# A change to a kernel

A Trainium2 kernel in raw Bass. Each change is traced through the code before it is run; then its result is given, and at the end why.

## The inputs

From the reference program:

~~~python
kernel_name = 'mk_conv_preact_d2_conv_nhwc256_313a43'
~~~

The reference program's inputs, by name, type and shape:

~~~text
x: float32 [4, 128, 128, 256]
L0_conv_ln_g: float32 [256]
L0_conv_ln_b: float32 [256]
L0_conv_in_proj_w: float32 [1024, 256]
L0_conv_conv_w: float32 [512, 4]
L0_conv_conv_b: float32 [512]
L0_conv_x_proj_w: float32 [48, 512]
L0_conv_dt_proj_w: float32 [512, 16]
L0_conv_dt_proj_b: float32 [512]
L0_conv_A_log: float32 [512, 16]
L0_conv_D: float32 [512]
L0_conv_out_proj_w: float32 [256, 512]
L0_conv_proj_w: float32 [256, 256]
L0_conv_proj_b: float32 [256]
L0_conv_skip_scale: float32 [1]
L1_conv_wg: float32 [3, 3, 256]
L1_conv_wg1: float32 [3, 3, 256]
L1_conv_g_gamma: float32 [256]
L1_conv_g_beta: float32 [256]
L1_conv_g_mean: float32 [256]
L1_conv_g_var: float32 [256]
L1_conv_g1_gamma: float32 [256]
L1_conv_g1_beta: float32 [256]
L1_conv_g1_mean: float32 [256]
L1_conv_g1_var: float32 [256]
L1_conv_out_gamma: float32 [256]
L1_conv_out_beta: float32 [256]
L1_conv_out_mean: float32 [256]
L1_conv_out_var: float32 [256]
~~~

## The kernel

This version passes the check below. Parts that the changes do not touch are left out, as marked.

~~~python
import numpy as np
import concourse.bass as bass
from concourse import mybir
from contextlib import ExitStack
F32 = mybir.dt.float32
BF16 = mybir.dt.bfloat16
U8 = mybir.dt.uint8
ALU = mybir.AluOpType
ACT = mybir.ActivationFunctionType
P = 128
T = 512
LEAD = 2
GN_EPS0, LN_EPS = 1e-5, 1e-5
GROUPS = 32
SERIES_BELOW = 2.0 ** -6
class Signal:
    def __init__(self, sem, per):
        self.sem, self.per = sem, per
    def of(self, t, k):
        return t * self.per + (LEAD * self.per + k)
def token_mixer(nc, a, debug=False):
    x = a["x"]
    B, H, W, C = x.shape
    L = H * W
    NCH = L // T
    Q = T // P
    KC = C // P
    DI = a["in_proj_wT"].shape[1] // 2
    KD = DI // P
    N = a["A_log"].shape[1]
    R = a["dt_proj_wT"].shape[0]
    DT0 = 3 * 2 * N
    TAPS = a["conv_w"].shape[1]
    HALO = TAPS - 1
# ... lines 35 to 38 left out
    with ctx:
        def sb(name, shape, dt=F32):
            return ctx.enter_context(nc.sbuf_tensor(name, shape, dt))
        def signal(name, per):
            s = Signal(ctx.enter_context(nc.semaphore(name)), per)
            signals.append(s)
            return s
        def sem(name):
            return ctx.enter_context(nc.semaphore(name))
# ... lines 48 to 55 left out
        in_w = sb("in_w", [P, KC, 2 * DI])
# ... lines 57 to 97 left out
        with (
# ... lines 99 to 104 left out
            nc.psum_tensor("stat_psum", [P, 2, 512], F32) as stat_psum,
# ... lines 106 to 114 left out
        ):
# ... lines 116 to 128 left out
            def _(dve):
                nc.vector.memset(zeros[:], 0.0)
                nc.vector.memset(minus_half[:], -0.5).then_inc(const_ready, 1)
                for b in range(B):
# ... lines 133 to 148 left out
                    nc.vector.tensor_tensor(stat_diff[:], stat_mv[:, 0, :], stat_mean[:], ALU.subtract).then_inc(stat_step, 1)
                    dve.wait_ge(stat_step, done + 3)
                    nc.vector.tensor_tensor(stat_diff[:], stat_diff[:], stat_diff[:], ALU.mult).then_inc(stat_step, 1)
                    dve.wait_ge(stat_step, done + 4)
                    nc.vector.tensor_tensor(stat_diff[:], stat_diff[:], stat_mv[:, 1, :], ALU.add).then_inc(stat_step, 1)
# ... lines 154 to 156 left out
                    nc.vector.tensor_scalar(stat_rstd[:], stat_psum[:, 1, 0:GROUPS], GN_EPS0, None, ALU.add).then_inc(stat_step, 1)
                    dve.wait_ge(stat_pow, b + 1)
                    nc.vector.tensor_copy(gn_scale[:, b, :], stat_rstd[:])
                    nc.vector.scalar_tensor_tensor(gn_shift[:, b, :], stat_mean[:], -1.0, stat_rstd[:],
                                                   ALU.mult, ALU.mult).then_inc(stat_step, 1)
# ... lines 162 to 178 left out
            def _(act):
                act.wait_ge(loaded, 16 * len(loads))
                nc.scalar.activation(decay[:], a_log[:], ACT.Exp).then_inc(act_ready, 1)
# ... lines 182 to 190 left out
def mixer_layer(nc, a, ctx, env):
    (B, L, NCH, Q, KC, C, DI, KD, N, R, DT0, TAPS, HALO, x_tok, x1_dram) = (
        env[k] for k in "B L NCH Q KC C DI KD N R DT0 TAPS HALO x_tok x1_dram".split())
    (ident, select, in_w, xp_w, dt_w, out_w, proj_w, conv_w, conv_b, dt_b, skip_D, decay, ln_g, ln_b,
     proj_b, skip_ident, zeros, minus_half, gn_scale, gn_shift, x1_mv) = (
        env[k] for k in ("ident select in_w xp_w dt_w out_w proj_w conv_w conv_b dt_b skip_D decay ln_g ln_b "
                         "proj_b skip_ident zeros minus_half gn_scale gn_shift x1_mv").split())
    def sb(name, shape, dt=F32):
        return ctx.enter_context(nc.sbuf_tensor(name, shape, dt))
    signals = []
    def signal(name, per):
        s = Signal(ctx.enter_context(nc.semaphore(name)), per)
        signals.append(s)
        return s
    xt = sb("xt", [P, Q, C])
    gy = sb("gy", [P, Q, C])
    gn_now = sb("gn_now", [P, 2, 32])
    eps = sb("eps", [P, Q])
    held = sb("held", [P, 2])
    bn1 = sb("bn1", [P, Q, 6])
    mv1 = sb("mv1", [P, Q, 2])
# ... lines 212 to 218 stand in the diff
    large = sb("large", [P, KD, T], U8)
    delta = sb("delta", [P, 2, KD, T])
    du = sb("du", [P, 2, KD, T])
    dtT = sb("dtT", [P, T])
    bc_high = sb("bc_high", [DT0, T], BF16)
    bc_mid = bc_high
    bc_rest = dtT[0:DT0, :]
    bc3 = sb("bc3", [DT0, 2, T], BF16)
    dA = sb("dA", [P, 2, KD, T + 1])
    hh = sb("hh", [P, 2, KD, T + 1])
    hc = sb("hc", [P, 2, KD, T])
    carry = sb("carry", [P, N, KD])
    xr = sb("xr", [P, Q, C])
    z2 = sb("z2", [P, Q, C])
    bn2 = sb("bn2", [P, Q, 6])
    mv2 = sb("mv2", [P, Q, 2])
    rstd2 = sb("rstd2", [P, Q])
    z2T = sb("z2T", [P, KC, T])
    x1 = sb("x1", [P, KC, T])
    x1_bn = sb("x1_bn", [P, 2 * NCH, 6])
    x1_batch = sb("x1_batch", [P, 2])
    y_ps = ctx.enter_context(nc.psum_tensor("y_ps", [P, KD, T], F32))
    B_ps = ctx.enter_context(nc.psum_tensor("B_ps", [P, T], F32))
    C_ps = ctx.enter_context(nc.psum_tensor("C_ps", [P, T], F32))
    G = ctx.enter_context(nc.psum_tensor("G", [P, 2, T], F32))
# ... lines 244 to 247 left out
    ln1_mv = signal("ln1_mv", 1)
    ln1_eps = signal("ln1_eps", 1)
    ln1_rstd = signal("ln1_rstd", 1)
# ... lines 251 to 259 stand in the diff
    dt_evac = signal("dt_evac", 1)
    bc_split = signal("bc_split", 1)
    bc_step = signal("bc_step", 3)
# ... lines 263 to 274 stand in the diff
    carry_zeroed = signal("carry_zeroed", 1)
    B_ready = signal("B_ready", N)
    C_ready = signal("C_ready", N)
    dBu_done = signal("dBu_done", N)
    scan_done = signal("scan_done", N)
# ... lines 280 to 287 stand in the diff
    ln2_rstd = signal("ln2_rstd", 1)
    ln2_norm = signal("ln2_norm", 1)
    z2_T = signal("z2_T", 1)
# ... lines 291 to 293 left out
    x1_evac = signal("x1_evac", 2)
    x1_stored = signal("x1_stored", 16)
    x1_stats = signal("x1_stats", 1)
# ... lines 297 to 302 stand in the diff
            t0 = b * NCH
            front(b, 0, t0, 0, alone=True)
            period(b, 0, t0, 0, has_back=False, has_front=True)
            with eng.Fori(0, NCH // 2 - 1) as i:
                period(b, i * 2 + 1, t0 + i * 2 + 1, 1, has_back=True, has_front=True)
                period(b, i * 2 + 2, t0 + i * 2 + 2, 0, has_back=True, has_front=True)
            period(b, NCH - 1, t0 + NCH - 1, 1, has_back=True, has_front=False)
            back(b, NCH - 1, t0 + NCH - 1, 1)
    def wait(eng, sig, t, k):
        eng.wait_ge(sig.sem, sig.of(t, k))
    @block.sync
    def _(sp):
        for s in signals:
            sp.sem_inc(s.sem, LEAD * s.per)
        def front(b, j, t, par, alone=False):
            wait(sp, gn_scaled, t - 1, 1)
            sp.dma_start(xt[:], x_tok[b, bass.ds(j * T, T), :].rearrange("(q p) c -> p q c", p=P)
# ... lines 320 to 335 left out
        def back(b, j, t, par):
            load_residual(b, j, t)
            store(b, j, t)
# ... lines 339 to 341 left out
    def _(pool):
# ... lines 343 to 345 left out
        def rstd(t, mv, out, got_mv, eps_added, done):
            wait(pool, got_mv, t, 1)
            nc.gpsimd.tensor_tensor(out[:], mv[:, :, 1], eps[:], ALU.add).then_inc(eps_added.sem, 1)
            wait(pool, eps_added, t, 1)
            nc.gpsimd.tensor_tensor(out[:], out[:], minus_half[:, 0:Q], ALU.pow).then_inc(done.sem, 1)
        def groups(tile):
            return tile[:].rearrange("p q (g c) -> p q g c", g=GROUPS)
        def per_group(tile):
            return tile.unsqueeze(3).broadcast_to([P, Q, GROUPS, C // GROUPS])
        def front_norm(b, t):
            wait(pool, x_loaded, t, 16)
            wait(pool, xn_T, t - 1, 1)
            nc.gpsimd.tensor_tensor(groups(gy), groups(xt), per_group(gn_now[:, 0:1]),
                                    ALU.mult).then_inc(gn_scaled.sem, 1)
# ... lines 360 to 394 stand in the diff
        act.wait_ge(zeroed, 1)
# ... lines 396 to 402 stand in the diff
                wait(act, scan_done, t - 1, N - 1 + n)
            for m in range(KD):
                last = nc.scalar.activation(dA[:, buf, m, 1:T + 1], delta[:, par, m], ACT.Exp,
                                            scale=decay[:, m, n:n + 1])
            last.then_inc(dA_ready.sem, 1)
            if n >= 2:
                wait(act, hC_done, t, n - 1)
                wait(act, carry_saved, t, n - 1)
            else:
                wait(act, hC_done, t - 1, N - 1 + n)
                wait(act, carry_saved, t - 1, N - 1 + n)
            nc.scalar.copy(hh[:, buf, :, 0], carry[:, n, :]).then_inc(carry_loaded.sem, 1)
            if n:
                save_carry(t, n - 1)
        def save_carry(t, n):
            wait(act, scan_done, t, n + 1)
            wait(act, carry_loaded, t, n + 1)
            nc.scalar.copy(carry[:, n, :], hh[:, n % 2, :, T]).then_inc(carry_saved.sem, 1)
        def front_xn(t, par):
            wait(act, xn_T, t, 1)
            for k in range(KC):
                nc.scalar.activation(xnT[:, par, k], G[:, k], ACT.Identity, bias=ln_b[:, k:k + 1],
# ... lines 425 to 449 stand in the diff
            nc.scalar.copy(dtT[DT0:DT0 + R, :], G[DT0:DT0 + R, 0]).then_inc(dt_evac.sem, 1)
            nc.scalar.copy(bc3[0:2 * N, par], G[0:2 * N, 0])
            nc.scalar.copy(bc_high[:], G[0:DT0, 0]).then_inc(bc_split.sem, 1)
        def front_dt(t, par, m0, m1):
            for m in range(m0, m1):
                wait(act, dtp_mm, t, m + 1)
# ... lines 456 to 468 stand in the diff
                nc.scalar.activation(z2T[:, k], G[:, k], ACT.Identity, bias=ln_b[:, k:k + 1],
                                     scale=ln_g[:, k:k + 1]).then_inc(z2_evac.sem, 1)
        def back_x1(t):
            wait(act, x1_stored, t - 1, 16)
            wait(act, x1_stats, t - 1, 1)
            for k in range(KC):
                wait(act, x1_mm, t, k + 1)
                nc.scalar.activation(x1[:, k], G[:, k], ACT.Identity, bias=proj_b[:, k:k + 1]
                                     ).then_inc(x1_evac.sem, 1)
        def front(b, j, t, par, alone=False):
            wait(act, carry_saved, t - 1, N)
            nc.scalar.copy(carry[:].rearrange("p n k -> p (n k)"), zeros[:]).then_inc(carry_zeroed.sem, 1)
# ... lines 481 to 524 stand in the diff
                wait(dve, hC_done, t, n - 1)
            else:
                wait(dve, carry_saved, t - 1, N - 1 + n)
# ... lines 528 to 539 stand in the diff
                wait(dve, y_acc, t, n - 1)
            else:
                wait(dve, y_acc, t - 1, N - 1 + n)
            nc.vector.tensor_tensor(hc[:, buf], hh[:, buf, :, 1:T + 1],
                                    C_ps[:].unsqueeze(1).broadcast_to([P, KD, T]), ALU.mult).then_inc(hC_done.sem, 1)
        def hold():
            nc.vector.memset(held[:, 0:1], 0.0)
        def moments(t, src, bn, mv, stats, got_mv):
            for q in range(Q):
                last = nc.vector.bn_stats(bn[:, q, :], src(q))
            last.then_inc(stats.sem, 1)
            wait(dve, stats, t, 1)
            hold()
            for q in range(Q):
                last = nc.vector.bn_aggr(mv[:, q, :], bn[:, q, :])
            last.then_inc(got_mv.sem, 1)
        def front_moments(t):
            wait(dve, gn_done, t, 1)
            moments(t, lambda q: gy[:, q, :], bn1, mv1, ln1_stats, ln1_mv)
        def front_norm(t):
            wait(dve, ln1_rstd, t, 1)
            for q in range(Q):
# ... lines 562 to 576 stand in the diff
            wait(dve, bc_split, t, 1)
            nc.vector.tensor_tensor(bc_rest, G[0:DT0, 0], bc_high[:], ALU.subtract).then_inc(bc_step.sem, 1)
            wait(dve, bc_step, t, 1)
            nc.vector.tensor_copy(bc_mid[:], bc_rest).then_inc(bc_step.sem, 1)
            nc.vector.tensor_copy(bc3[2 * N:4 * N, par], dtT[2 * N:4 * N, :])
# ... lines 582 to 609 stand in the diff
            for k in range(KC):
                last = nc.vector.bn_stats(x1_bn[:, bass.ds(j * 2 + k, 1), :], x1[:, k])
            last.then_inc(x1_stats.sem, 1)
# ... lines 613 to 644 stand in the diff
            wait(dve, x1_stats, t, 1)
            hold()
            nc.vector.bn_aggr(x1_batch[:], x1_bn[:].rearrange("p n s -> p (n s)")).then_inc(x1_total, 1)
            dve.wait_ge(x1_total, b * 2 + 1)
            nc.vector.tensor_copy(x1_mv[:, :, bass.ds(b, 1)], x1_batch[:].unsqueeze(2)).then_inc(x1_total, 1)
            dve.wait_ge(x1_total, b * 2 + 2)
        batch(dve, front, period, back)
    @block.tensor
    def _(pe):
        def spread_B(t, par, n):
            if n == 0:
                wait(pe, bc_step, t, 3)
            wait(pe, dBu_done, t, n)
            nc.tensor.matmul(B_ps[:], select[:, n, :], bc3[:, par], start=True, stop=True).then_inc(B_ready.sem, 1)
# ... lines 659 to 661 left out
        def add_y(t, n):
            if n == 0:
                wait(pe, y_evac, t - 1, KD)
            wait(pe, hC_done, t, n + 1)
# ... lines 666 to 702 stand in the diff
                if m >= 2:
# ... lines 704 to 717 stand in the diff
                    last = nc.tensor.matmul(o, xs[:, par, m, q * P:(q + 1) * P], out_w[:, m, :],
                                            start=(m == 0), stop=(m == KD - 1))
                    for k in range(KC if m == 0 else 0):
                        nc.tensor.matmul(G[:, q // 2, (q % 2) * C + k * P:(q % 2) * C + (k + 1) * P],
# ... lines 722 to 731 stand in the diff
            last.then_inc(z2_T.sem, 1)
        def back_proj(t, k0, k1):
            if k0 == 0:
                wait(pe, z2_evac, t, 2)
                wait(pe, xr_loaded, t, 16)
            for k in range(k0, k1):
                for c in range(KC):
                    last = nc.tensor.matmul(G[:, k], proj_w[:, c, bass.ds(k, P, KC)], z2T[:, c],
                                            start=(c == 0), stop=(c == KC - 1))
                    for q in range(Q if c == 0 else 0):
                        nc.tensor.matmul(G[:, k, q * P:(q + 1) * P], xr[:, q, bass.ds(k, P, KC)], ident[:],
                                         start=False, stop=False, skip_group_check=True)
# ... lines 744 to 782 stand in the diff
K_STEPS, DT, BN_EPS, GN_EPS1 = 5, 0.2, 1e-3, 1e-5
ROWS = 4
def diffusion_layer(nc, a, ctx, ident, minus_half, x1_mv, B, H, W, C):
    KC = C // P
    NR = H // ROWS
    M = ROWS * W
    assert W == P and M == T and KC == 2 and NR % 2 == 0 and NR >= 6
# ... lines 790 to 792 left out
    def sb(name, shape, dt=F32):
        return ctx.enter_context(nc.sbuf_tensor(name, shape, dt))
    signals = []
    def signal(name, per):
        s = Signal(ctx.enter_context(nc.semaphore(name)), per)
        signals.append(s)
        return s
    def wait(eng, sig, t, k):
        eng.wait_ge(sig.sem, sig.of(t, k))
# ... lines 802 to 814 left out
    with (
        nc.psum_tensor("g2_psum", [P, 2, 512], F32) as g2_psum,
# ... lines 817 to 821 left out
    ):
# ... lines 823 to 827 left out
        def _(dve):
# ... lines 829 to 833 left out
            nc.vector.tensor_scalar(bn_s[:], bn_in[:, :, 3, :], BN_EPS, None, ALU.add).then_inc(c_step, 1)
            dve.wait_ge(c_pow, 1)
            nc.vector.tensor_tensor(bn_s[:], bn_s[:], bn_in[:, :, 0, :], ALU.mult).then_inc(c_step, 1)
            dve.wait_ge(c_step, 2)
            nc.vector.tensor_tensor(bn_b[:], bn_in[:, :, 2, :], bn_s[:], ALU.mult).then_inc(c_step, 1)
            dve.wait_ge(c_step, 3)
            nc.vector.tensor_tensor(bn_b[:], bn_in[:, :, 1, :], bn_b[:], ALU.subtract).then_inc(c_step, 1)
# ... lines 841 to 846 left out
            nc.vector.tensor_tensor(g2_var[:], x1_mv[:, 0, :], g2_mean[:], ALU.subtract).then_inc(c_step, 1)
            dve.wait_ge(c_step, 6)
            nc.vector.tensor_tensor(g2_var[:], g2_var[:], g2_var[:], ALU.mult).then_inc(c_step, 1)
            dve.wait_ge(c_step, 7)
            nc.vector.tensor_tensor(g2_var[:], g2_var[:], x1_mv[:, 1, :], ALU.add).then_inc(c_step, 1)
            dve.wait_ge(c_mean, 2)
            nc.vector.tensor_scalar(g2_scale[:], g2_psum[:, 1, 0:B], GN_EPS1, None, ALU.add).then_inc(c_step, 1)
# ... lines 854 to 862 left out
        def _(pool):
            half = minus_half[:, 0:3 * KC].rearrange("p (a k) -> p a k", k=KC)
            pool.wait_ge(c_step, 1)
            nc.gpsimd.tensor_tensor(bn_s[:], bn_s[:], half, ALU.pow).then_inc(c_pow, 1)
# ... lines 867 to 960 left out
        def prep(b, r, u, par, top=False, bottom=False):
# ... lines 962 to 980 left out
        def period(b, r, u, par, finishes, prepares, bottom=False):
# ... lines 982 to 988 left out
    def _(act):
        def norm(b, u, par):
            scale, bias = g2_now[:, 0:1], g2_now[:, 1:2]
# ... lines 992 to 1004 left out
        def squares(u):
            wait(act, sob, u, 4)
            nc.scalar.activation(flat(gy[:]), flat(gy[:]), ACT.Square, scale=0.5)
            nc.scalar.activation(flat(gx[:]), flat(gx[:]), ACT.Square, scale=0.5).then_inc(squared.sem, 1)
        def fluxes(u, conv):
# ... lines 1010 to 1015 left out
            for k in range(KC):
                scale, bias = bn_s[:, conv, k:k + 1], bn_b[:, conv, k:k + 1]
# ... lines 1018 to 1026 left out
        def finish_relu(u):
            wait(act, h_done, u, K_STEPS)
            wait(act, fo_T, u - 1, 1)
            for k in range(KC):
                last = nc.scalar.activation(fo[:, k], hb[:, (K_STEPS - 1) % 3, k, :, 1:W + 1], ACT.Relu,
                                            bias=bn_b[:, 2, k:k + 1], scale=bn_s[:, 2, k:k + 1])
# ... lines 1033 to 1039 left out
        def prep(b, r, u, par, top=False, bottom=False):
            nc.scalar.copy(g2_now[:, 0:1], g2_scale[:, bass.ds(b, 1)])
            nc.scalar.copy(g2_now[:, 1:2], g2_shift[:, bass.ds(b, 1)]).then_inc(batch_norm, 1)
# ... lines 1043 to 1050 left out
        def period(b, r, u, par, finishes, prepares, bottom=False):
# ... lines 1052 to 1063 left out
    def _(pool):
        tt = nc.gpsimd.tensor_tensor
        def sums(u):
# ... lines 1067 to 1070 left out
            tt(sum_w[:].rearrange(rows), left, right, ALU.add).then_inc(sums_done.sem, 1)
            tt(dif_w[:].rearrange(rows), right, left, ALU.subtract).then_inc(sums_done.sem, 1)
        def old_factor(u, par):
            wait(pool, coef, u, 9)
            tt(flat(c_old[:, par]), flat(dd[:]), flat(dbx[:]), ALU.subtract).then_inc(old_done.sem, 1)
            wait(pool, old_done, u, 1)
            tt(flat(c_old[:, par]), flat(c_old[:, par]), flat(dby[:]), ALU.subtract).then_inc(old_done.sem, 1)
        def channel_factors(u, par):
# ... lines 1079 to 1082 left out
            tt(flat(dv[:]), flat(dd[:]), flat(ay[:]), ALU.mult).then_inc(dv_done.sem, 1)
# ... lines 1084 to 1087 left out
            tt(c_same[:, par, 1], dby[:, 1], dv[:, 1], ALU.subtract).then_inc(dv_done.sem, 1)
        def sources(u, par):
# ... lines 1090 to 1093 left out
            tt(src2[:], c_old[:, par], fsrc, ALU.mult).then_inc(src_steps.sem, 1)
            wait(pool, e2_done, u, 4)
            wait(pool, acc_done, u - 1, 1)
            tt(src1[:], c_own[:, par], fsrc, ALU.mult).then_inc(src_steps.sem, 1)
            wait(pool, src_steps, u, 2)
            tt(flat(src2[:]), flat(src2[:]), flat(src[:, par]), ALU.add).then_inc(src_steps.sem, 1)
            wait(pool, src_steps, u, 3)
            tt(flat(src1[:]), flat(src1[:]), flat(src2[:]), ALU.add).then_inc(src_steps.sem, 1)
        def old_term(u, par, it):
# ... lines 1103 to 1108 left out
            tt(q_old[:], c_old[:, par], state(par, it - 1)[:, :, :, 1:W + 1], ALU.mult).then_inc(q_old_done.sem, 1)
            wait(pool, q_old_done, u, 2 * (it - 2) + 1)
            tt(flat(q_old[:]), flat(q_old[:]), flat(src[:, par]), ALU.add).then_inc(q_old_done.sem, 1)
        def add_residual(u):
            wait(pool, fo_done, u, 1)
            wait(pool, xres_loaded, u, 16)
            tt(flat(fo[:]), flat(fo[:]), flat(xres[:]), ALU.add).then_inc(added.sem, 1)
        def prep(b, r, u, par, top=False, bottom=False):
# ... lines 1117 to 1122 left out
        def period(b, r, u, par, finishes, prepares, bottom=False):
# ... lines 1124 to 1138 left out
    def _(dve):
        tt, stt, ts = nc.vector.tensor_tensor, nc.vector.scalar_tensor_tensor, nc.vector.tensor_scalar
        def step(u, par, it):
# ... lines 1142 to 1151 left out
            tt(q_left[:], c_left[:, par], h[:, :, :, 0:W], ALU.mult).then_inc(q_left_done.sem, 1)
            tt(q_right[:], c_right[:, par], h[:, :, :, 2:W + 2], ALU.mult).then_inc(q_right_done.sem, 1)
            if it:
                tt(q_own[:], c_own[:, par], h[:, :, :, 1:W + 1], ALU.mult).then_inc(q_own_done.sem, 1)
# ... lines 1156 to 1159 left out
            tt(flat(q_moved[:]), flat(c_moved[:, par]), flat(moved_ps[:]), ALU.mult).then_inc(q_moved_done.sem, 1)
            wait(dve, q_moved_done, u, 2 * it + 1)
            wait(dve, q_same_done, u, it + 1)
            tt(flat(q_moved[:]), flat(q_moved[:]), flat(q_same[:]), ALU.add).then_inc(q_moved_done.sem, 1)
# ... lines 1164 to 1172 left out
            tt(new[:, :, :, 1:W + 1], acc_ps[:], q_moved[:], ALU.add).then_inc(h_done.sem, 1)
# ... lines 1174 to 1179 left out
        def sobel(u):
# ... lines 1181 to 1184 left out
            stt(sum_w[:].rearrange(rows), sn[:, :, :, 1:W + 1].rearrange(rows), 2.0, sum_w[:].rearrange(rows),
                ALU.mult, ALU.add).then_inc(sob.sem, 1)
            tt(flat(gx[:]), flat(dif_w[:, :, 0:ROWS]), flat(dif_w[:, :, 2:ROWS + 2]), ALU.add).then_inc(sob.sem, 1)
            wait(dve, sob, u, 1)
            tt(flat(gy[:]), flat(sum_w[:, :, 2:ROWS + 2]), flat(sum_w[:, :, 0:ROWS]), ALU.subtract).then_inc(sob.sem, 1)
            wait(dve, sob, u, 2)
            stt(flat(gx[:]), flat(dif_w[:, :, 1:ROWS + 1]), 2.0, flat(gx[:]), ALU.mult, ALU.add).then_inc(sob.sem, 1)
        def diffusivities(u):
            wait(dve, squared, u, 1)
            ts(gy[:], gy[:], 1.0, None, ALU.add).then_inc(coef.sem, 1)
            ts(gx[:], gx[:], 1.0, None, ALU.add).then_inc(coef.sem, 1)
            wait(dve, coef, u, 2)
            tt(flat(pq[:]), flat(gy[:]), flat(gx[:]), ALU.mult).then_inc(coef.sem, 1)
            tt(flat(den[:]), flat(gy[:]), flat(gx[:]), ALU.add).then_inc(coef.sem, 1)
            wait(dve, coef, u, 4)
            stt(flat(den[:]), flat(den[:]), 2 * DT, flat(pq[:]), ALU.mult, ALU.add).then_inc(coef.sem, 1)
# ... lines 1201 to 1205 left out
            tt(flat(dd[:]), flat(pq[:]), flat(den[:]), ALU.mult).then_inc(coef.sem, 1)
            stt(flat(dbx[:]), flat(gx[:]), 2 * DT, flat(den[:]), ALU.mult, ALU.mult).then_inc(coef.sem, 1)
            stt(flat(dby[:]), flat(gy[:]), 2 * DT, flat(den[:]), ALU.mult, ALU.mult).then_inc(coef.sem, 1)
# ... lines 1209 to 1232 left out
        def prep(b, r, u, par, top=False, bottom=False):
# ... lines 1234 to 1239 left out
        def period(b, r, u, par, finishes, prepares, bottom=False):
# ... lines 1241 to 1313 left out
        def prep(b, r, u, par, top=False, bottom=False):
# ... lines 1315 to 1320 left out
        def period(b, r, u, par, finishes, prepares, bottom=False):
# ... lines 1322 to 1334 left out
    N = 16
# ... lines 1336 to 1360 left out
def kernel(**inputs):
# ... lines 1362 to 1368 left out
    B, H, W, C = given["x"].shape
# ... lines 1370 to 1373 left out
~~~

## The check

Each version is built for the chip and then run in the instruction-level simulator with its race detector on. The run must end, and the outputs must be finite and agree with the reference within bounds. A version can fail by a data race, a semaphore race, a deadlock, NaN or inf, wrong values, a read of memory that it has not written, or a refusal by the build. The simulator fills memory that was never written with NaN and refuses most reads of bytes that still belong to an earlier tile. The race detector takes semaphore waits and drains, with what follows from them, as order. Queue order serves between TensorE's matmuls and transposes, except in the row-tile case below; on another engine it does not order a compute instruction's write after an earlier compute instruction's read, whatever the distance. It also counts as data races, when nothing orders them, two engines on one PSUM bank and 32-partition quadrant, reads included; two matmuls from different row tiles of one tiling mode into one bank and quadrant; and two Pool instructions in which different Q7 cores both read or both write the same 16 partitions, the cores being counted from each operand's start partition. A wait on an engine's compute instruction covers its earlier compute instructions. Most reads of SBUF or PSUM bytes last written under another tensor's name are refused, padding included.

## Change 1, to the kernel above

~~~diff
--- before.py
+++ after.py
@@ -212,7 +212,7 @@
     rstd1 = sb("rstd1", [P, Q])
     xnT = sb("xnT", [P, 2, KC, T])
     xi = sb("xi", [P, KD, HALO + T])
-    zs = sb("zs", [P, 2, KD, T])
+    zs = sb("zs", [P, KD, T])
     xs = sb("xs", [P, 2, KD, T])
     ta = sb("ta", [P, KD, T])
     tb = sb("tb", [P, KD, T])
@@ -251,9 +251,11 @@
     ln1_norm = signal("ln1_norm", 1)
     xn_T = signal("xn_T", 1)
     xn_evac = signal("xn_evac", 2)
-    xz_mm = signal("xz_mm", 2 * KD)
+    xi_mm = signal("xi_mm", KD)
+    z_mm = signal("z_mm", KD)
     halo_moved = signal("halo_moved", 1)
-    xz_evac = signal("xz_evac", 2 * KD)
+    xi_evac = signal("xi_evac", KD)
+    z_evac = signal("z_evac", KD)
     conv_step = signal("conv_step", KD * TAPS)
     xs_done = signal("xs_done", KD)
     xdbl_mm = signal("xdbl_mm", 1)
@@ -263,12 +265,13 @@
     bc_mid_done = signal("bc_mid_done", 2)
     dtp_mm = signal("dtp_mm", KD)
     dtp_evac = signal("dtp_evac", KD)
-    sp_exp = signal("sp_exp", 1)
-    sp_ln = signal("sp_ln", 1)
+    sp_exp = signal("sp_exp", 2)
+    sp_poly = signal("sp_poly", 2)
+    sp_ln = signal("sp_ln", 2)
     series = signal("series", 4)
-    chosen = signal("chosen", 2)
-    delta_done = signal("delta_done", 1)
-    du_done = signal("du_done", 1)
+    chosen = signal("chosen", 4)
+    delta_done = signal("delta_done", 2)
+    du_done = signal("du_done", 2)
     dA_ready = signal("dA_ready", N)
     carry_loaded = signal("carry_loaded", N)
     carry_saved = signal("carry_saved", N)
@@ -280,8 +283,9 @@
     hC_done = signal("hC_done", N)
     y_acc = signal("y_acc", N)
     y_evac = signal("y_evac", KD)
-    yg_done = signal("yg_done", 1)
+    yg_done = signal("yg_done", KD)
     outp_mm = signal("outp_mm", Q)
+    z2_copied = signal("z2_copied", 2)
     ln2_stats = signal("ln2_stats", 1)
     ln2_mv = signal("ln2_mv", 1)
     ln2_eps = signal("ln2_eps", 1)
@@ -297,6 +301,7 @@
     x1_total = ctx.enter_context(nc.semaphore("x1_total"))
     gn_batch = ctx.enter_context(nc.semaphore("gn_batch"))
     zeroed = ctx.enter_context(nc.semaphore("zeroed"))
+    halves = [slice(0, KD // 2), slice(KD // 2, KD)]
     block = ctx.enter_context(nc.Block())
     def batch(eng, front, period, back):
         with eng.Fori(0, B) as b:
@@ -360,35 +365,53 @@
             wait(pool, gn_scaled, t, 1)
             nc.gpsimd.tensor_tensor(groups(gy), groups(gy), per_group(gn_now[:, 1:2]),
                                     ALU.add).then_inc(gn_done.sem, 1)
+        def front_series(t, par):
+            for i, half in enumerate(halves):
+                wait(pool, sp_poly, t, i + 1)
+                nc.gpsimd.tensor_tensor(ta[:, half], ta[:, half], tb[:, half], ALU.mult).then_inc(series.sem, 1)
+                wait(pool, series, t, 2 * i + 1)
+                nc.gpsimd.tensor_tensor(ta[:, half], ta[:, half], du[:, par, half], ALU.add).then_inc(series.sem, 1)
+        def front_delta(t, par):
+            for i, half in enumerate(halves):
+                wait(pool, chosen, t, 2 * i + 2)
+                nc.gpsimd.tensor_tensor(delta[:, par, half], delta[:, par, half], ta[:, half],
+                                        ALU.add).then_inc(delta_done.sem, 1)
+            for i, half in enumerate(halves):
+                wait(pool, delta_done, t, i + 1)
+                nc.gpsimd.tensor_tensor(du[:, par, half], delta[:, par, half], xs[:, par, half],
+                                        ALU.mult).then_inc(du_done.sem, 1)
+        def front_rstd(t):
             rstd(t, mv1, rstd1, ln1_mv, ln1_eps, ln1_rstd)
-        def front_series(t, par):
-            e = du[:, par]
-            for k, (other, op) in enumerate(((e, ALU.mult), (e, ALU.mult), (e, ALU.add))):
-                wait(pool, series, t, k + 1)
-                nc.gpsimd.tensor_tensor(ta[:], ta[:], other, op).then_inc(series.sem, 1)
-            wait(pool, chosen, t, 2)
-            nc.gpsimd.tensor_tensor(delta[:, par], delta[:, par], ta[:], ALU.add).then_inc(delta_done.sem, 1)
-            wait(pool, delta_done, t, 1)
-            nc.gpsimd.tensor_tensor(du[:, par], delta[:, par], xs[:, par], ALU.mult).then_inc(du_done.sem, 1)
         def front(b, j, t, par, alone=False):
             nc.gpsimd.tensor_copy(gn_now[:, 0:1, :], gn_scale[:, bass.ds(b, 1), :])
             nc.gpsimd.tensor_copy(gn_now[:, 1:2, :], gn_shift[:, bass.ds(b, 1), :]).then_inc(gn_batch, 1)
             pool.wait_ge(gn_batch, b + 1)
             front_norm(b, t)
+            front_rstd(t)
             front_series(t, par)
+            front_delta(t, par)
         def gate(t, par):
-            wait(pool, y_evac, t, KD)
-            nc.gpsimd.tensor_tensor(xs[:, par], xs[:, par], zs[:, par], ALU.mult).then_inc(yg_done.sem, 1)
+            wait(pool, z_evac, t, KD)
+            for m in range(KD):
+                wait(pool, y_evac, t, m + 1)
+                nc.gpsimd.tensor_tensor(xs[:, par, m], xs[:, par, m], zs[:, m], ALU.mult).then_inc(yg_done.sem, 1)
+        def back_rstd(t):
+            rstd(t, mv2, rstd2, ln2_mv, ln2_eps, ln2_rstd)
         def period(b, j, t, par, has_back, has_front):
             if has_front:
                 front_norm(b, t + 1)
             if has_back:
-                rstd(t - 1, mv2, rstd2, ln2_mv, ln2_eps, ln2_rstd)
+                gate(t - 1, 1 - par)
+            if has_front:
+                front_rstd(t + 1)
+            if has_back:
+                back_rstd(t - 1)
             if has_front:
                 front_series(t + 1, 1 - par)
+                front_delta(t + 1, 1 - par)
+        def back(b, j, t, par):
             gate(t, par)
-        def back(b, j, t, par):
-            rstd(t, mv2, rstd2, ln2_mv, ln2_eps, ln2_rstd)
+            back_rstd(t)
         batch(pool, front, period, back)
     @block.scalar
     def _(act):
@@ -396,7 +419,7 @@
         def scan_step(t, par, n):
             buf = n % 2
             if n == 0:
-                wait(act, delta_done, t, 1)
+                wait(act, delta_done, t, 2)
             if n >= 2:
                 wait(act, scan_done, t, n - 1)
             else:
@@ -425,25 +448,28 @@
                                      scale=ln_g[:, k:k + 1]).then_inc(xn_evac.sem, 1)
         def front_halo(t, first):
             wait(act, conv_step, t - 1, KD * TAPS)
-            wait(act, xz_evac, t - 1, KD)
+            wait(act, xi_evac, t - 1, KD)
             if first:
                 nc.scalar.copy(xi[:, :, 0:HALO], zeros[:, 0:KD * HALO].rearrange("p (k h) -> p k h", h=HALO)
                                ).then_inc(halo_moved.sem, 1)
             else:
                 nc.scalar.copy(xi[:, :, 0:HALO], xi[:, :, T:T + HALO]).then_inc(halo_moved.sem, 1)
-        def front_xz(t, par, m0, m1):
+        def front_xi(t, m0, m1):
             if m0 == 0:
                 wait(act, halo_moved, t, 1)
             for m in range(m0, m1):
-                wait(act, xz_mm, t, m + 1)
-                if m < KD:
-                    nc.scalar.copy(xi[:, m, HALO:], G[:, m % 2]).then_inc(xz_evac.sem, 1)
-                else:
-                    nc.scalar.activation(zs[:, par, m - KD], G[:, m % 2], ACT.Silu).then_inc(xz_evac.sem, 1)
+                wait(act, xi_mm, t, m + 1)
+                nc.scalar.copy(xi[:, m, HALO:], G[:, m % 2]).then_inc(xi_evac.sem, 1)
+        def gate_silu(t, m0, m1):
+            if m0 == 0:
+                wait(act, yg_done, t - 1, KD)
+            for m in range(m0, m1):
+                wait(act, z_mm, t, m + 1)
+                nc.scalar.activation(zs[:, m], G[:, m % 2], ACT.Silu).then_inc(z_evac.sem, 1)
         def front_silu(t, par):
             wait(act, outp_mm, t - 2, Q)
             for m in range(KD):
-                wait(act, conv_step, t, KD * (TAPS - 1) + m + 1)
+                wait(act, conv_step, t, 2 * TAPS * (m // 2) + 2 * (TAPS - 1) + m % 2 + 1)
                 nc.scalar.activation(xs[:, par, m], ta[:, m], ACT.Silu).then_inc(xs_done.sem, 1)
         def front_bc(t, par):
             wait(act, xdbl_mm, t, 1)
@@ -456,13 +482,26 @@
                 v = G[:, (m + 1) % 2]
                 nc.scalar.activation(du[:, par, m], v, ACT.Abs, bias=dt_b[:, m:m + 1])
                 nc.scalar.activation(delta[:, par, m], v, ACT.Relu, bias=dt_b[:, m:m + 1]).then_inc(dtp_evac.sem, 1)
-        def front_softplus(t, par):
-            wait(act, dtp_evac, t, KD)
-            nc.scalar.activation(du[:, par], du[:, par], ACT.Exp, scale=-1.0).then_inc(sp_exp.sem, 1)
-            wait(act, sp_exp, t, 1)
-            nc.scalar.activation(ta[:], du[:, par], ACT.Copy, bias=-0.5, scale=1.0 / 3).then_inc(series.sem, 1)
-            wait(act, chosen, t - 1, 2)
-            nc.scalar.activation(tb[:], du[:, par], ACT.Ln, bias=1.0).then_inc(sp_ln.sem, 1)
+        def front_softplus(t, par, i):
+            half = halves[i]
+            wait(act, dtp_evac, t, KD // 2 * (i + 1))
+            nc.scalar.activation(du[:, par, half], du[:, par, half], ACT.Exp, scale=-1.0).then_inc(sp_exp.sem, 1)
+            wait(act, sp_exp, t, i + 1)
+            if i == 0:
+                wait(act, delta_done, t - 1, 2)
+                wait(act, xs_done, t, KD)
+            nc.scalar.activation(ta[:, half], du[:, par, half], ACT.Copy, bias=-0.5, scale=1.0 / 3)
+            nc.scalar.activation(tb[:, half], du[:, par, half], ACT.Square).then_inc(sp_poly.sem, 1)
+        def front_ln(t, par, i):
+            wait(act, series, t, 2 * i + 1)
+            nc.scalar.activation(tb[:, halves[i]], du[:, par, halves[i]], ACT.Ln, bias=1.0).then_inc(sp_ln.sem, 1)
+        def back_copy(t, q0, q1):
+            if q0 == 0:
+                wait(act, z2_T, t - 1, 1)
+            for i in range(q0 // 2, q1 // 2):
+                wait(act, outp_mm, t, 2 * i + 2)
+                nc.scalar.copy(z2[:, 2 * i:2 * i + 2, :].rearrange("p q c -> p (q c)"), G[:, i]
+                               ).then_inc(z2_copied.sem, 1)
         def back_z2(t):
             wait(act, z2_T, t, 1)
             for k in range(KC):
@@ -481,44 +520,66 @@
             act.wait_ge(carry_zeroed.sem, b + (LEAD + 1))
             front_xn(t, par)
             front_halo(t, True)
-            front_xz(t, par, 0, 2 * KD)
+            front_xi(t, 0, KD)
             front_silu(t, par)
             front_bc(t, par)
-            front_dt(t, par, 0, KD)
-            front_softplus(t, par)
+            for i in range(2):
+                front_dt(t, par, 2 * i, 2 * i + 2)
+                front_softplus(t, par, i)
+            for i in range(2):
+                front_ln(t, par, i)
         def period(b, j, t, par, has_back, has_front):
             for n in range(N):
                 scan_step(t, par, n)
+                f, fp, u = t + 1, 1 - par, t - 1
+                if has_back:
+                    if n == 2:
+                        back_copy(u, 0, 2)
+                    if n == 3:
+                        back_copy(u, 2, 4)
                 if has_front:
-                    f, fp = t + 1, 1 - par
-                    if n == 3:
+                    if n == 4:
                         front_xn(f, fp)
                         front_halo(f, False)
-                    if 4 <= n < 4 + KD:
-                        front_xz(f, fp, 2 * (n - 4), 2 * (n - 4) + 2)
+                    if n == 5:
+                        front_xi(f, 0, 2)
+                    if n == 6:
+                        front_xi(f, 2, 4)
                     if n == 7:
                         front_silu(f, fp)
                     if n == 8:
                         front_bc(f, fp)
-                    if n == 9:
-                        front_dt(f, fp, 0, KD)
                     if n == 10:
-                        front_softplus(f, fp)
-                if has_back and n == 11:
-                    back_z2(t - 1)
-                if has_back and n == 12:
-                    back_x1(t - 1)
+                        front_dt(f, fp, 0, 2)
+                        front_softplus(f, fp, 0)
+                    if n == 11:
+                        front_dt(f, fp, 2, 4)
+                        front_softplus(f, fp, 1)
+                    if n == 12:
+                        front_ln(f, fp, 0)
+                    if n == 13:
+                        front_ln(f, fp, 1)
+                if n == 12:
+                    gate_silu(t, 0, 2)
+                if n == 13:
+                    gate_silu(t, 2, 4)
+                if has_back:
+                    if n == 14:
+                        back_z2(u)
+                    if n == 15:
+                        back_x1(u)
             save_carry(t, N - 1)
         def back(b, j, t, par):
+            back_copy(t, 0, Q)
             back_z2(t)
             back_x1(t)
         batch(act, front, period, back)
     @block.vector
     def _(dve):
-        def scan_step(t, par, n):
+        def make_dBu(t, par, n):
             buf = n % 2
             if n == 0:
-                wait(dve, du_done, t, 1)
+                wait(dve, du_done, t, 2)
             wait(dve, B_ready, t, n + 1)
             if n >= 2:
                 wait(dve, carry_saved, t, n - 1)
@@ -528,12 +589,16 @@
                 wait(dve, hC_done, t - 1, N - 1 + n)
             nc.vector.tensor_tensor(hh[:, buf, :, 1:T + 1], du[:, par],
                                     B_ps[:].unsqueeze(1).broadcast_to([P, KD, T]), ALU.mult).then_inc(dBu_done.sem, 1)
+        def scan(t, n):
+            buf = n % 2
             wait(dve, dA_ready, t, n + 1)
             wait(dve, carry_loaded, t, n + 1)
             wait(dve, dBu_done, t, n + 1)
             states = hh[:, buf].rearrange("p k t -> p (k t)")
             nc.vector.tensor_tensor_scan(states, dA[:, buf].rearrange("p k t -> p (k t)"), states, 0.0,
                                          ALU.mult, ALU.add).then_inc(scan_done.sem, 1)
+        def make_hC(t, n):
+            buf = n % 2
             wait(dve, C_ready, t, n + 1)
             wait(dve, scan_done, t, n + 1)
             if n >= 2:
@@ -562,15 +627,17 @@
                 last = nc.vector.tensor_scalar(gy[:, q, :], gy[:, q, :], mv1[:, q, 0:1], rstd1[:, q:q + 1],
                                                ALU.subtract, ALU.mult)
             last.then_inc(ln1_norm.sem, 1)
-        def front_conv(t):
-            wait(dve, delta_done, t - 1, 1)
-            for m in range(KD):
-                wait(dve, xz_evac, t, m + 1)
+        def front_conv(t, m0, m1):
+            if m0 == 0:
+                wait(dve, delta_done, t - 1, 2)
+            for m in range(m0, m1):
+                wait(dve, xi_evac, t, m + 1)
                 nc.vector.tensor_scalar(ta[:, m], xi[:, m, 0:T], conv_w[:, m, 0:1], conv_b[:, m:m + 1],
                                         ALU.mult, ALU.add).then_inc(conv_step.sem, 1)
+            first = m0 * TAPS
             for tap in range(1, TAPS):
-                for m in range(KD):
-                    wait(dve, conv_step, t, KD * (tap - 1) + m + 1)
+                for m in range(m0, m1):
+                    wait(dve, conv_step, t, first + (m1 - m0) * (tap - 1) + m - m0 + 1)
                     nc.vector.scalar_tensor_tensor(ta[:, m], xi[:, m, tap:tap + T], conv_w[:, m, tap:tap + 1],
                                                    ta[:, m], ALU.mult, ALU.add).then_inc(conv_step.sem, 1)
         def front_bc(t, par):
@@ -582,28 +649,28 @@
             wait(dve, bc_step, t, 2)
             nc.vector.tensor_tensor(bc3[4 * N:6 * N, par], dtT[4 * N:6 * N, :], bc_mid[4 * N:6 * N, :],
                                     ALU.subtract).then_inc(bc_step.sem, 1)
-        def front_choose(t, par):
-            wait(dve, sp_exp, t, 1)
-            nc.vector.tensor_scalar(large[:], du[:, par], SERIES_BELOW, None, ALU.is_ge).then_inc(chosen.sem, 1)
-            wait(dve, chosen, t, 1)
-            wait(dve, sp_ln, t, 1)
-            wait(dve, series, t, 4)
+        def front_choose(t, par, i):
+            half = halves[i]
+            wait(dve, sp_exp, t, i + 1)
+            nc.vector.tensor_scalar(large[:, half], du[:, par, half], SERIES_BELOW, None, ALU.is_ge).then_inc(chosen.sem, 1)
+            wait(dve, chosen, t, 2 * i + 1)
+            wait(dve, sp_ln, t, i + 1)
+            wait(dve, series, t, 2 * i + 2)
             hold()
-            nc.vector.copy_predicated(ta[:], large[:], tb[:]).then_inc(chosen.sem, 1)
+            nc.vector.copy_predicated(ta[:, half], large[:, half], tb[:, half]).then_inc(chosen.sem, 1)
         def y_out(t, par):
             wait(dve, y_acc, t, N)
             for m in range(KD):
                 nc.vector.scalar_tensor_tensor(xs[:, par, m], xs[:, par, m], skip_D[:, m:m + 1], y_ps[:, m],
                                                ALU.mult, ALU.add).then_inc(y_evac.sem, 1)
         def back_moments(t):
-            wait(dve, outp_mm, t, Q)
-            moments(t, lambda q: G[:, q // 2, (q % 2) * C:(q % 2 + 1) * C], bn2, mv2, ln2_stats, ln2_mv)
+            wait(dve, z2_copied, t, 2)
+            moments(t, lambda q: z2[:, q, :], bn2, mv2, ln2_stats, ln2_mv)
         def back_norm(t):
             wait(dve, ln2_rstd, t, 1)
-            wait(dve, z2_T, t - 1, 1)
             for q in range(Q):
-                last = nc.vector.tensor_scalar(z2[:, q, :], G[:, q // 2, (q % 2) * C:(q % 2 + 1) * C],
-                                               mv2[:, q, 0:1], rstd2[:, q:q + 1], ALU.subtract, ALU.mult)
+                last = nc.vector.tensor_scalar(z2[:, q, :], z2[:, q, :], mv2[:, q, 0:1], rstd2[:, q:q + 1],
+                                               ALU.subtract, ALU.mult)
             last.then_inc(ln2_norm.sem, 1)
         def back_stats(j, t):
             wait(dve, x1_evac, t, 2)
@@ -613,32 +680,45 @@
         def front(b, j, t, par, alone=False):
             front_moments(t)
             front_norm(t)
-            front_conv(t)
+            front_conv(t, 0, 2)
+            front_conv(t, 2, 4)
             front_bc(t, par)
-            front_choose(t, par)
+            front_choose(t, par, 0)
+            front_choose(t, par, 1)
         def period(b, j, t, par, has_back, has_front):
+            f, fp, u = t + 1, 1 - par, t - 1
+            make_dBu(t, par, 0)
             for n in range(N):
-                scan_step(t, par, n)
-                f, fp = t + 1, 1 - par
-                if has_back and n == 1:
-                    back_moments(t - 1)
-                if has_back and n == 2:
-                    back_norm(t - 1)
-                if has_back and n == 13:
-                    back_stats(j - 1, t - 1)
+                scan(t, n)
+                if has_back and n == 0:
+                    y_out(u, fp)
+                if n < N - 1:
+                    make_dBu(t, par, n + 1)
+                make_hC(t, n)
                 if has_front:
+                    if n == 0:
+                        front_moments(f)
                     if n == 1:
-                        front_moments(f)
-                    if n == 2:
                         front_norm(f)
+                    if n == 5:
+                        front_conv(f, 0, 2)
                     if n == 6:
-                        front_conv(f)
+                        front_conv(f, 2, 4)
                     if n == 8:
                         front_bc(f, fp)
-                    if n == 12:
-                        front_choose(f, fp)
+                    if n == 13:
+                        front_choose(f, fp, 0)
+                    if n == 14:
+                        front_choose(f, fp, 1)
+                if has_back:
+                    if n == 3:
+                        back_moments(u)
+                    if n == 4:
+                        back_norm(u)
+                    if n == 15:
+                        back_stats(j - 1, u)
+        def back(b, j, t, par):
             y_out(t, par)
-        def back(b, j, t, par):
             back_moments(t)
             back_norm(t)
             back_stats(j, t)
@@ -666,37 +746,49 @@
             for m in range(KD):
                 last = nc.tensor.matmul(y_ps[:, m], ident[:], hc[:, n % 2, m], start=(n == 0), stop=(n == N - 1))
             last.then_inc(y_acc.sem, 1)
-        def front_T(t, first, after_front):
+        def front_T(t, alone, after_back):
             wait(pe, ln1_norm, t, 1)
-            if first:
+            if alone:
                 wait(pe, x1_evac, t - 1, 2)
-            elif after_front:
+            elif after_back:
+                wait(pe, z2_copied, t - 2, 2)
+            else:
                 wait(pe, dtp_evac, t - 1, KD)
-            else:
-                wait(pe, ln2_norm, t - 2, 1)
             for k in range(KC):
                 for q in range(Q):
                     last = nc.tensor.transpose(G[:, k, q * P:(q + 1) * P], gy[:, q, k * P:(k + 1) * P], ident[:])
             last.then_inc(xn_T.sem, 1)
-        def front_xz(t, par, m0, m1):
+        def front_xi(t, par, m0, m1):
             for m in range(m0, m1):
                 if m < 2:
                     wait(pe, xn_evac, t, 2)
                 else:
-                    wait(pe, xz_evac, t, m - 1)
+                    wait(pe, xi_evac, t, m - 1)
                 for k in range(KC):
                     last = nc.tensor.matmul(G[:, m % 2], in_w[:, k, m * P:(m + 1) * P], xnT[:, par, k],
                                             start=(k == 0), stop=(k == KC - 1))
-                last.then_inc(xz_mm.sem, 1)
+                last.then_inc(xi_mm.sem, 1)
+        def gate_z(t, par, m0, m1, has_front):
+            for m in range(m0, m1):
+                if m >= 2:
+                    wait(pe, z_evac, t, m - 1)
+                elif has_front:
+                    wait(pe, dtp_evac, t + 1, KD)
+                else:
+                    wait(pe, z2_copied, t - 1, 2)
+                for k in range(KC):
+                    last = nc.tensor.matmul(G[:, m % 2], in_w[:, k, (KD + m) * P:(KD + m + 1) * P], xnT[:, par, k],
+                                            start=(k == 0), stop=(k == KC - 1))
+                last.then_inc(z_mm.sem, 1)
         def front_xdbl(t, par):
-            wait(pe, xz_evac, t, 2 * KD)
+            wait(pe, xi_evac, t, KD)
             for m in range(KD):
                 wait(pe, xs_done, t, m + 1)
                 last = nc.tensor.matmul(G[0:DT0 + R, 0], xp_w[:, m, :], xs[:, par, m], start=(m == 0), stop=(m == KD - 1))
             last.then_inc(xdbl_mm.sem, 1)
-        def front_dt(t):
+        def front_dt(t, m0, m1):
             wait(pe, dt_evac, t, 1)
-            for m in range(KD):
+            for m in range(m0, m1):
                 if m == 1:
                     wait(pe, bc_split, t, 1)
                     wait(pe, bc_step, t, 1)
@@ -704,14 +796,11 @@
                     wait(pe, dtp_evac, t, m - 1)
                 nc.tensor.matmul(G[:, (m + 1) % 2], dt_w[DT0:DT0 + R, m * P:(m + 1) * P], dtT[DT0:DT0 + R, :],
                                  start=True, stop=True).then_inc(dtp_mm.sem, 1)
-        def back_out(t, par, last_one, q0, q1):
+        def back_out(t, par, q0, q1):
             if q0 == 0:
-                wait(pe, yg_done, t, 1)
+                wait(pe, yg_done, t, KD)
                 wait(pe, x1_evac, t - 1, 2)
-                if last_one:
-                    wait(pe, dtp_evac, t, KD)
-                else:
-                    wait(pe, dtp_evac, t + 1, KD)
+                wait(pe, z_evac, t, KD)
             for q in range(q0, q1):
                 o = G[:, q // 2, (q % 2) * C:(q % 2 + 1) * C]
                 for m in range(KD):
@@ -722,10 +811,10 @@
                                          xnT[:, par, k, q * P:(q + 1) * P], skip_ident[:],
                                          start=False, stop=False, skip_group_check=True)
                 last.then_inc(outp_mm.sem, 1)
-        def back_T(t, after_front):
+        def back_T(t, after_z):
             wait(pe, ln2_norm, t, 1)
-            if after_front:
-                wait(pe, dtp_evac, t + 2, KD)
+            if after_z:
+                wait(pe, z_evac, t + 1, KD)
             for k in range(KC):
                 for q in range(Q):
                     last = nc.tensor.transpose(G[:, k, q * P:(q + 1) * P], z2[:, q, k * P:(k + 1) * P], ident[:])
@@ -744,39 +833,50 @@
                 last.then_inc(x1_mm.sem, 1)
         def front(b, j, t, par, alone=False):
             front_T(t, True, False)
-            front_xz(t, par, 0, 2 * KD)
+            front_xi(t, par, 0, KD)
             front_xdbl(t, par)
-            front_dt(t)
+            front_dt(t, 0, KD)
             spread_B(t, par, 0)
         def period(b, j, t, par, has_back, has_front):
-            f, fp = t + 1, 1 - par
+            f, fp, u = t + 1, 1 - par, t - 1
             for n in range(N):
                 spread_C(t, par, n)
+                if n < N - 1:
+                    spread_B(t, par, n + 1)
                 if n:
                     add_y(t, n - 1)
-                if n < N - 1:
-                    spread_B(t, par, n + 1)
                 if has_back:
-                    if n < 2:
-                        back_out(t - 1, 1 - par, False, 2 * n, 2 * n + 2)
-                    if n == 11:
-                        back_T(t - 1, has_front)
-                    if 12 <= n < 12 + KC:
-                        back_proj(t - 1, n - 12, n - 11)
+                    if n == 1:
+                        back_out(u, fp, 0, 2)
+                    if n == 2:
+                        back_out(u, fp, 2, 4)
                 if has_front:
                     if n == 3:
-                        front_T(f, False, not has_back)
-                    if 4 <= n < 4 + KD:
-                        front_xz(f, fp, 2 * (n - 4), 2 * (n - 4) + 2)
-                    if n == 8:
+                        front_T(f, False, has_back)
+                    if n == 4:
+                        front_xi(f, fp, 0, 2)
+                    if n == 5:
+                        front_xi(f, fp, 2, 4)
+                    if n == 7:
                         front_xdbl(f, fp)
                     if n == 9:
-                        front_dt(f)
+                        front_dt(f, 0, 2)
+                    if n == 10:
+                        front_dt(f, 2, 4)
+                if n == 11:
+                    gate_z(t, par, 0, 2, has_front)
+                if n == 12:
+                    gate_z(t, par, 2, 4, has_front)
+                if has_back:
+                    if n == 13:
+                        back_T(u, True)
+                    if n == 14:
+                        back_proj(u, 0, KC)
             add_y(t, N - 1)
             if has_front:
                 spread_B(f, fp, 0)
         def back(b, j, t, par):
-            back_out(t, par, True, 0, Q)
+            back_out(t, par, 0, Q)
             back_T(t, False)
             back_proj(t, 0, KC)
         batch(pe, front, period, back)
~~~

### Trace

1. Hunks, in order.
- `zs` loses its parity axis: [P, KD, T].
- Signals: `xz_*` splits into `xi_*`/`z_*`. `sp_exp`, `sp_ln`, `delta_done` and `du_done` go to 2, `chosen` to 4, `yg_done` to KD. `sp_poly` and `z2_copied` are new, and `halves` is added.
- Pool: series in two halves, per-m gate moved one period later, rstd split out.
- ACT: z path becomes `gate_silu`; softplus and Ln are halved; `back_copy` moves G to `z2`; new schedule.
- DVE: `scan_step` split in three, conv and choose halved, layer-norm 2 works on `z2`, `y_out` moves to the next period.
- PE: `gate_z` added, G waits changed, `spread_B` ahead of `add_y`.

2. G, two banks, middle period t (u=t-1, f=t+1). `back_out(u)` waits `yg_done`, `x1_evac` u-1 and `z_evac` u; the last earlier users of G are `gate_z(u)` and `back_proj(u-1)`, so both are closed. `front_T(f)` waits `z2_copied, t - 2`, which with argument f is u: closed. `front_xi` waits `xn_evac` 2, then `xi_evac` m-1. xdbl waits `xi_evac` KD. dt m=0 goes to bank 1 after `dt_evac`; m=1 goes to bank 0 after `bc_split` and `bc_step` 1, which covers the DVE read. `gate_z` m=0,1 wait `dtp_evac` f,KD. `back_T` waits `z_evac` u+1=t. `back_proj` waits both `z2_evac`.

3. G at the edges. In the first period there is no back, so `front_T` waits `dtp_evac` f-1=t, the front's own last use. In the last period there is no front, so `gate_z` waits `z2_copied` t-1. In `back`, `back_T(t, False)` waits `ln2_norm`, which follows `z2_copied` through DVE. The next batch's front waits `x1_evac`. No bank is overwritten unread.

4. Is `back_copy` addressed properly? With Q=4 and C=256, i=0 takes `z2` rows 0:2, 512 values, from bank 0, where q=0 and q=1 stand, after `outp_mm` 2. i=1 takes bank 1 after 4. PE may be writing bank 1 during the first copy, another bank. `z2` is free through `z2_T` t-1; `back_norm` works in place after `ln2_rstd`, which follows the `bn_stats` reads.

5. Single `zs`: can Silu of tile t overwrite values that the gate of u still reads? `wait(act, yg_done, t - 1, KD)` stands before the first m, and `gate` increments KD times. Closed. The gate itself waits `z_evac` KD and `y_evac` m+1.

6. `xnT` is now read late by `gate_z(t)` (n=11,12) and `back_out(t)` (next period n=1,2). The overwriter of the same parity is `front_xn(t+2)`, which waits on `xn_T` from `front_T` at n=3 of that next period. The Trainium skill says that matmuls complete in program order, so this increment covers the earlier reads.

7. `xs`: `y_out(u)` waits `y_acc` N, later on PE than xdbl's read. Pool's du product was awaited as `du_done` 2 by `make_dBu(u, 0)`. `front_silu(f)` waits `outp_mm` f-2=u, after gate and matmul. `y_ps` is held by `add_y` n=0 waiting `y_evac` t-1,KD.

8. Softplus halves. `sp_exp` i+1 follows `dtp_evac` 2 or 4. `ta` is overwritten after `delta_done` t-1,2 and `xs_done` KD. `sp_poly`, placed on Square, covers Copy. Pool increments `series` 1 (mult), 2 (add), 3, 4; Ln waits 1 or 3, so `tb` is no longer being read as the square. DVE waits 2 or 4, and `chosen` runs 1,2,3,4 in order. Pool waits 2 or 4 before adding. The polynomial (E/3-1/2)E²+E matches the old one.

9. Could Pool's write of `du` strike a reader of E? It follows `delta_done`, hence `chosen` 2i+2, hence Ln (`sp_ln`) and the series add (`series` 2i+2), with the `large` compare earlier on DVE. `large` is rewritten after DVE itself waited `delta_done` t-1 in conv, so its previous predicated copy had finished. ACT rewriting `delta` and `du` in period t follows its waits on `scan_done` t, later than the last readers of that parity.

10. Conv counts, two m per call. First half ends at 2*TAPS; second has `first = 2*TAPS`. Silu m=3 waits 2*TAPS + 2(TAPS-1) + 2 = 4*TAPS, the last increment; m=0 waits 2(TAPS-1)+1, the last tap of m=0. The halo still waits `conv_step` and `xi_evac` KD.

11. Scan reorder. `make_dBu(n+1)` comes before `make_hC(n)`. Its buffer was used by step n-1; it waits `hC_done` n and `carry_saved` n, both covering step n-1. `hC(n-1)` is already issued and `save_carry(n-1)` sits in ACT's step n. B_ps for n+1 is issued at PE's step n after `spread_C(n)`, whose own wait line is left out; B_ps and C_ps are separate banks. `make_hC(n)` needs `add_y(n-2)`, in PE's step n-1. No cycle.

12. Deadlock through the extras, middle period:
- PE n=1 needs the gate, which needs DVE n=0 `y_out`. ACT n=2,3 copies need PE n=1,2. PE n=3 needs ACT n=3.
- ACT n=4 needs PE n=3, PE n=4 needs ACT n=4, ACT n=5 needs PE n=4; DVE n=5 needs ACT n=5 and DVE n=6 needs ACT n=6; ACT n=7 needs DVE n=6.
- PE n=7 needs ACT n=7, ACT n=8 needs PE n=7, DVE n=8 needs ACT n=8, PE n=9 needs both. PE n=10 needs ACT n=10, which needs PE n=9.
- PE n=11 needs ACT n=11; ACT n=12 needs PE n=11 and Pool's series, whose preceding `back_rstd` needs DVE n=3. DVE n=13,14 need ACT n=12,13. PE n=13 needs ACT n=13, PE n=14 needs ACT n=14, ACT n=15 needs PE n=14, DVE n=15 needs ACT n=15.

Each engine's scan work for step n stands before its extra, so every chain goes forward.

13. Edge order: front on Pool is series then delta; ACT issues both softplus halves, then both Ln, and DVE chooses 0 then 1. After the last period, `back` does `y_out`, gate, `back_out`, copy in a consistent order. Negative tiles are met by the `LEAD` increments, e.g. `outp_mm` at t=0 needs 4 of 8.

14. Semaphore sources: each new signal has one incrementing engine besides the SP start value; `series` loses its mix of ACT and Pool. The operands that the change adds or rewrites start at partition 0, Pool touches no PSUM, and `zs` shrinks SBUF use.

15. No fault stands. The riskiest access is the late read of the single `zs` and of `xnT`; `wait(act, yg_done, t - 1, KD)` closes the first and PE order before `xn_T` the second. A pass is the forecast, with the left-out SP and `spread_C` lines as remaining doubt.

Verdict before the run: it passes the check (chance of passing: 88 in 100).

### Result

The version passed the check.

## Why change 1 passed

A near version failed with a data race:

~~~text
PsumBankConflict: PSUM bank conflict (core 0): Activation READ(G) and the earlier PE WRITE(G) both use PSUM bank 6, partitions 0-31, and nothing orders them: the earlier instruction is PE instruction #181 and engine Activation is only synchronized with PE instructions through #175.
Prior Instruction I-5396 :  PE Matmult out=[dt.float32@G_set+256:[[1024, 128], [1, 256]]] in=[dt.float32@out_w_set+768:[[1024, 128], [1, 256]], dt.float32@xs_set+1664:[[4096, 128], [1, 128]]] start_tensor_calc=False stop_tensor_calc=True tile_size=(128, 128) tile_position=(0, 0)  update:S[outp_mm]++1
[cut]
~~~

From that version to this one:

~~~diff
--- before.py
+++ after.py
@@ -286,5 +286,5 @@
     yg_done = signal("yg_done", KD)
     outp_mm = signal("outp_mm", Q)
-    z2_copied = signal("z2_copied", Q)
+    z2_copied = signal("z2_copied", 2)
     ln2_stats = signal("ln2_stats", 1)
     ln2_mv = signal("ln2_mv", 1)
@@ -499,7 +499,8 @@
             if q0 == 0:
                 wait(act, z2_T, t - 1, 1)
-            for q in range(q0, q1):
-                wait(act, outp_mm, t, q + 1)
-                nc.scalar.copy(z2[:, q, :], G[:, q // 2, (q % 2) * C:(q % 2 + 1) * C]).then_inc(z2_copied.sem, 1)
+            for i in range(q0 // 2, q1 // 2):
+                wait(act, outp_mm, t, 2 * i + 2)
+                nc.scalar.copy(z2[:, 2 * i:2 * i + 2, :].rearrange("p q c -> p (q c)"), G[:, i]
+                               ).then_inc(z2_copied.sem, 1)
         def back_z2(t):
             wait(act, z2_T, t, 1)
@@ -664,5 +665,5 @@
                                                ALU.mult, ALU.add).then_inc(y_evac.sem, 1)
         def back_moments(t):
-            wait(dve, z2_copied, t, Q)
+            wait(dve, z2_copied, t, 2)
             moments(t, lambda q: z2[:, q, :], bn2, mv2, ln2_stats, ln2_mv)
         def back_norm(t):
@@ -751,5 +752,5 @@
                 wait(pe, x1_evac, t - 1, 2)
             elif after_back:
-                wait(pe, z2_copied, t - 2, Q)
+                wait(pe, z2_copied, t - 2, 2)
             else:
                 wait(pe, dtp_evac, t - 1, KD)
@@ -775,5 +776,5 @@
                     wait(pe, dtp_evac, t + 1, KD)
                 else:
-                    wait(pe, z2_copied, t - 1, Q)
+                    wait(pe, z2_copied, t - 1, 2)
                 for k in range(KC):
                     last = nc.tensor.matmul(G[:, m % 2], in_w[:, k, (KD + m) * P:(KD + m + 1) * P], xnT[:, par, k],
~~~

The easiest place to break was the copy of `G` into `z2`, because PE is still writing `G` while ACT reads it. With C = 256 (`KC == 2`), `G[:, q // 2, (q % 2) * C:...]` puts q = 0 and q = 1 in one bank and q = 2 and q = 3 in the next. `wait(act, outp_mm, t, 2 * i + 2)` lets the copy of bank `i` start only when both its halves are finished; PE then writes at most the other bank of `G`.

The near version waited `outp_mm, t, q + 1`, so the q = 0 copy could start while PE wrote q = 1 beside it. The message fits: the PE write is at `G_set+256`, with `xs_set+1664` (3·512 + 128, so m = 3, q = 1), and it carries `outp_mm`. A q group holds 4 + 2 = 6 matmuls, so ACT synchronized through #175 had q = 0 alone, and #181 ends q = 1. The reader is likely the q = 0 copy.

The rule, in the message and in the Trainium skill's PSUM page, goes by bank and 32-partition quadrant. Disjoint columns do not help; the skill measured such collisions on trn2.

The trace in hindsight. The forecast was right. Step 4 decided it: it set both halves of bank 0 behind `outp_mm` 2 and left PE only bank 1, which is what the near version lacked. Step 15 ranked `zs` and `xnT` as riskier; the near run shows the `G` copy failing.

Step 12 is false at "Each engine's scan work for step n stands before its extra": on DVE at n = 0, `y_out(u, fp)` stands after `scan(t, n)` but before `make_dBu(t, par, n + 1)` and `make_hC(t, n)`. No cycle follows, since `y_out` waits only on `y_acc` of u, complete with the `add_y(t, N - 1)` after the step loop of PE's previous period, which only `spread_B(f, fp, 0)` follows there.

Step 11 left `spread_C`'s wait unseen; the pass settles that doubt and the SP lines for the simulator.

To carry over. When a PSUM evacuation moves to another engine and overlaps later matmuls, map each slice to its bank, and check that the wait covers every matmul writing that bank, not only the slice being read.
